# Alternating SBUF-held and DRAM-held chunks in the statistics and final phases, with half the chunks kept and a single-loop `over_chunks`

A Trainium2 kernel in raw Bass, reviewed for correctness before it was run.

## The reference

~~~python
import numpy as np
import jax
import jax.numpy as jnp
def _softmax(x, axis=-1):
    return jax.nn.softmax(x, axis=axis)
def _gelu(x):
    return jax.nn.gelu(x, approximate=True)
def _silu(x):
    return jax.nn.silu(x)
def _sigmoid(x):
    return jax.nn.sigmoid(x)
def _layernorm(x, axis=-1, eps=1e-05):
    m = jnp.mean(x, axis=axis, keepdims=True)
    v = jnp.var(x, axis=axis, keepdims=True)
    return (x - m) / jnp.sqrt(v + eps)
def _scatter_add(tgt, idx, src, axis=0):
    return tgt.at[idx].add(src)
def _segment_sum(src, seg, n):
    return jax.ops.segment_sum(src, seg, n)
kernel_name = 'mk_gnn_resnorm_d2_gnn_r64_693cf9'
def setup_inputs(seed: int=0):
    np.random.seed(seed)
    _w = jnp.asarray
    def _rec_inputs():
        import jax
        import jax.numpy as jnp
        _gk = jax.random.key(seed)
        x = -0.000202 + 1 * jax.random.normal(jax.random.fold_in(_gk, 1), (100000, 64), jnp.float32)
        src = jax.random.randint(jax.random.fold_in(_gk, 2), (50000,), 0, 100000, jnp.int32)
        dst = jnp.minimum((100000 * jax.random.uniform(jax.random.fold_in(_gk, 3), (50000,)) ** 2.0).astype(jnp.int32), 99999)
        _o = jnp.argsort(dst, stable=True)
        src = src[_o]
        dst = dst[_o]
        edge_type_64 = jax.random.randint(jax.random.fold_in(_gk, 13), (50000,), 0, 64, jnp.int32)
        edge_weight1 = jax.random.uniform(jax.random.fold_in(_gk, 14), (50000, 1), jnp.float32, 0.0, 0.999998)
        return (x, src, dst, edge_type_64, edge_weight1)
    x, src, dst, edge_type_64, edge_weight1 = _rec_inputs()
    def _L0_gnn_setup():
        import jax, jax.numpy as jnp
        import numpy as np
        N = 100000
        E = 25000
        D_IN = 64
        D_H = 64
        EPS = 1e-05
        def _sage_conv(x, src, dst, Wl, bl, Wr, n_nodes):
            msg = x[src]
            agg = jax.ops.segment_sum(msg, dst, num_segments=n_nodes)
            deg = jax.ops.segment_sum(jnp.ones((src.shape[0], 1), x.dtype), dst, num_segments=n_nodes)
            agg = agg / jnp.maximum(deg, 1.0)
            return agg @ Wl.T + bl + x @ Wr.T
        def _layer_norm(h, g, b):
            mu = jnp.mean(h, axis=-1, keepdims=True)
            var = jnp.mean(jnp.square(h - mu), axis=-1, keepdims=True)
            return (h - mu) * jax.lax.rsqrt(var + EPS) * g + b
        key = jax.random.key(seed)
        ks = jax.random.split(key, 12)
        x = jax.random.normal(ks[0], (N, D_IN), dtype=jnp.float32)
        edge_index = jax.random.randint(ks[1], (2, E), 0, N, dtype=jnp.int32)
        s1 = 1.0 / np.sqrt(D_IN)
        s2 = 1.0 / np.sqrt(D_H)
        return {'x': x, 'edge_index': edge_index, 'W1l': jax.random.uniform(ks[2], (D_H, D_IN), jnp.float32, -s1, s1), 'b1l': jnp.zeros((D_H,), jnp.float32), 'W1r': jax.random.uniform(ks[3], (D_H, D_IN), jnp.float32, -s1, s1), 'g1': jnp.ones((D_H,), jnp.float32), 'beta1': jnp.zeros((D_H,), jnp.float32), 'W2l': jax.random.uniform(ks[4], (D_H, D_H), jnp.float32, -s2, s2), 'b2l': jnp.zeros((D_H,), jnp.float32), 'W2r': jax.random.uniform(ks[5], (D_H, D_H), jnp.float32, -s2, s2), 'g2': jnp.ones((D_H,), jnp.float32), 'beta2': jnp.zeros((D_H,), jnp.float32)}
    _L0_gnn_all = _L0_gnn_setup()
    _L0_gnn_in = {k: v for k, v in _L0_gnn_all.items() if k in ('W1l', 'b1l', 'W1r', 'g1', 'beta1', 'W2l', 'b2l', 'W2r', 'g2', 'beta2')}
    del _L0_gnn_all
    def _L1_gnn_setup():
        import jax, jax.numpy as jnp
        import numpy as np
        N_NODES = 50000
        N_EDGES = 25000
        IN_F = 64
        OUT_F = 64
        NUM_RELS = 64
        NUM_BASES = 64
        BN_EPS = 1e-05
        key = jax.random.key(seed)
        ks = jax.random.split(key, 12)
        node_feats = jax.random.normal(ks[0], (N_NODES, IN_F), dtype=jnp.float32)
        src = jax.random.randint(ks[1], (N_EDGES,), 0, N_NODES, dtype=jnp.int32)
        dst = jax.random.randint(ks[2], (N_EDGES,), 0, N_NODES, dtype=jnp.int32)
        etype = jax.random.randint(ks[3], (N_EDGES,), 0, NUM_RELS, dtype=jnp.int32)
        norm = jax.random.uniform(ks[4], (N_EDGES, 1), dtype=jnp.float32)
        basis = jax.random.normal(ks[5], (NUM_BASES, IN_F, OUT_F), dtype=jnp.float32) * (1.0 / np.sqrt(IN_F))
        comp = jax.random.normal(ks[6], (NUM_RELS, NUM_BASES), dtype=jnp.float32) * (1.0 / np.sqrt(NUM_BASES))
        bias = jnp.zeros((OUT_F,), dtype=jnp.float32)
        res_w = jax.random.normal(ks[7], (OUT_F, IN_F), dtype=jnp.float32) * (1.0 / np.sqrt(IN_F))
        res_b = jnp.zeros((OUT_F,), dtype=jnp.float32)
        gamma = jnp.ones((OUT_F,), dtype=jnp.float32)
        beta = jnp.zeros((OUT_F,), dtype=jnp.float32)
        return {'node_feats': node_feats, 'src': src, 'dst': dst, 'etype': etype, 'norm': norm, 'basis': basis, 'comp': comp, 'bias': bias, 'res_w': res_w, 'res_b': res_b, 'gamma': gamma, 'beta': beta}
    _L1_gnn_all = _L1_gnn_setup()
    _L1_gnn_in = {k: v for k, v in _L1_gnn_all.items() if k in ('basis', 'comp', 'bias', 'res_w', 'res_b', 'gamma', 'beta')}
    del _L1_gnn_all
    return {'x': x, 'src': src, 'dst': dst, 'edge_type_64': edge_type_64, 'edge_weight1': edge_weight1, 'L0_gnn_W1l': _L0_gnn_in['W1l'], 'L0_gnn_b1l': _L0_gnn_in['b1l'], 'L0_gnn_W1r': _L0_gnn_in['W1r'], 'L0_gnn_g1': _L0_gnn_in['g1'], 'L0_gnn_beta1': _L0_gnn_in['beta1'], 'L0_gnn_W2l': _L0_gnn_in['W2l'], 'L0_gnn_b2l': _L0_gnn_in['b2l'], 'L0_gnn_W2r': _L0_gnn_in['W2r'], 'L0_gnn_g2': _L0_gnn_in['g2'], 'L0_gnn_beta2': _L0_gnn_in['beta2'], 'L1_gnn_basis': _L1_gnn_in['basis'], 'L1_gnn_comp': _L1_gnn_in['comp'], 'L1_gnn_bias': _L1_gnn_in['bias'], 'L1_gnn_res_w': _L1_gnn_in['res_w'], 'L1_gnn_res_b': _L1_gnn_in['res_b'], 'L1_gnn_gamma': _L1_gnn_in['gamma'], 'L1_gnn_beta': _L1_gnn_in['beta']}
def reference(x, src, dst, edge_type_64, edge_weight1, L0_gnn_W1l, L0_gnn_b1l, L0_gnn_W1r, L0_gnn_g1, L0_gnn_beta1, L0_gnn_W2l, L0_gnn_b2l, L0_gnn_W2r, L0_gnn_g2, L0_gnn_beta2, L1_gnn_basis, L1_gnn_comp, L1_gnn_bias, L1_gnn_res_w, L1_gnn_res_b, L1_gnn_gamma, L1_gnn_beta):
    import jax
    import jax.numpy as jnp
    def _L0_gnn_ref(x, edge_index, W1l, b1l, W1r, g1, beta1, W2l, b2l, W2r, g2, beta2):
        import jax, jax.numpy as jnp
        import numpy as np
        N = 100000
        E = 25000
        D_IN = 64
        D_H = 64
        EPS = 1e-05
        def _sage_conv(x, src, dst, Wl, bl, Wr, n_nodes):
            msg = x[src]
            agg = jax.ops.segment_sum(msg, dst, num_segments=n_nodes)
            deg = jax.ops.segment_sum(jnp.ones((src.shape[0], 1), x.dtype), dst, num_segments=n_nodes)
            agg = agg / jnp.maximum(deg, 1.0)
            return agg @ Wl.T + bl + x @ Wr.T
        def _layer_norm(h, g, b):
            mu = jnp.mean(h, axis=-1, keepdims=True)
            var = jnp.mean(jnp.square(h - mu), axis=-1, keepdims=True)
            return (h - mu) * jax.lax.rsqrt(var + EPS) * g + b
        src, dst = (edge_index[0], edge_index[1])
        n = x.shape[0]
        h = _sage_conv(x, src, dst, W1l, b1l, W1r, n)
        h = jax.nn.relu(_layer_norm(h, g1, beta1))
        res = h
        h = _sage_conv(h, src, dst, W2l, b2l, W2r, n)
        h = jax.nn.relu(_layer_norm(h, g2, beta2))
        return h + res
    def _L1_gnn_ref(node_feats, src, dst, etype, norm, basis, comp, bias, res_w, res_b, gamma, beta):
        import jax, jax.numpy as jnp
        import numpy as np
        N_NODES = 50000
        N_EDGES = 25000
        IN_F = 64
        OUT_F = 64
        NUM_RELS = 64
        NUM_BASES = 64
        BN_EPS = 1e-05
        N = node_feats.shape[0]
        R = comp.shape[0]
        W = jnp.einsum('rb,bio->rio', comp, basis)
        msg = node_feats[src] * norm
        seg = etype.astype(jnp.int32) * N + dst
        s = jax.ops.segment_sum(msg, seg, num_segments=R * N)
        s = s.reshape(R, N, -1)
        h = jnp.einsum('rni,rio->no', s, W) + bias
        h = jax.nn.relu(h)
        res = jax.nn.relu(node_feats @ res_w.T + res_b)
        y = h + res
        mean = jnp.mean(y, axis=0)
        var = jnp.var(y, axis=0)
        return (y - mean) * jax.lax.rsqrt(var + BN_EPS) * gamma + beta
    edge_index = jnp.stack([src, dst])
    x = _layernorm(x + _L0_gnn_ref(x, edge_index, L0_gnn_W1l, L0_gnn_b1l, L0_gnn_W1r, L0_gnn_g1, L0_gnn_beta1, L0_gnn_W2l, L0_gnn_b2l, L0_gnn_W2r, L0_gnn_g2, L0_gnn_beta2), axis=-1)
    x = _layernorm(x + _L1_gnn_ref(x, src, dst, edge_type_64, edge_weight1, L1_gnn_basis, L1_gnn_comp, L1_gnn_bias, L1_gnn_res_w, L1_gnn_res_b, L1_gnn_gamma, L1_gnn_beta), axis=-1)
    return x
_drawn_inputs = setup_inputs
def setup_inputs(seed=0):
    import zlib
    import numpy as np
    out = dict(_drawn_inputs(seed))
    spreads = {'L0_gnn_b1l': (0.0, 0.1),
     'L0_gnn_g1': (1.0, 0.2),
     'L0_gnn_beta1': (0.0, 0.1),
     'L0_gnn_b2l': (0.0, 0.1),
     'L0_gnn_g2': (1.0, 0.2),
     'L0_gnn_beta2': (0.0, 0.1),
     'L1_gnn_bias': (0.0, 0.1),
     'L1_gnn_res_b': (0.0, 0.1),
     'L1_gnn_gamma': (1.0, 0.2),
     'L1_gnn_beta': (0.0, 0.1)}
    factors = {}
    for name, (base, spread) in spreads.items():
        noise = np.random.default_rng([zlib.crc32(name.encode()), seed]).standard_normal(out[name].shape)
        drawn = base * np.exp(spread * noise) if base else spread * noise
        out[name] = jnp.asarray(drawn.astype(out[name].dtype))
    for name, factor in factors.items():
        out[name] = (out[name] * factor).astype(out[name].dtype)
    return out
~~~

## The kernel before

This version passed the check below.

Parts that the change does not touch are left out, as marked.

~~~python
import concourse.bass as bass
from concourse import mybir
from contextlib import ExitStack
N = 100000
E = 50000
D = 64
R = 64
B = 64
EPS = 1e-5
P = 128
TILES = -(-E // (8 * P)) * 8
LAST_TILE = E // P
LAST_ROWS = E - LAST_TILE * P
BLOCKS = 4
TB = TILES // BLOCKS
SUPERS = TILES // 8
HALF = P // 2
RTILES = -(-(E // HALF + R) // 16) * 8
HB = -(-2 * RTILES // P)
RSUPERS = RTILES // 8
RTB = RTILES // BLOCKS
J = 16
CH = P * J
CHUNKS = -(-N // CH)
PLAST = (N - (CHUNKS - 1) * CH) // J
assert PLAST * J == N - (CHUNKS - 1) * CH and CHUNKS == SUPERS and TILES % 8 == 0
KEEP = 20
assert KEEP % 4 == 0
TRASH = N
DUMP = N + 1
TROWS = CHUNKS * CH
assert TROWS >= DUMP + 2 * P
fp32 = mybir.dt.float32
bf16 = mybir.dt.bfloat16
i32 = mybir.dt.int32
ALU = mybir.AluOpType
ACT = mybir.ActivationFunctionType
AX = mybir.AxisListType
ds = bass.ds
VECS = ["b1", "g1", "be1", "b2", "g2", "be2", "bias", "res_b", "gamma", "beta"]
class Scope:
    def __init__(self, nc, tag):
        self.nc, self.tag, self.stack, self.sems = nc, tag, ExitStack(), []
    def sb(self, name, shape, dt=fp32):
        return self.stack.enter_context(self.nc.sbuf_tensor(f"{self.tag}_{name}", shape, dt))
    def ps(self, name, shape, dt=fp32):
        return self.stack.enter_context(self.nc.psum_tensor(f"{self.tag}_{name}", shape, dt))
    def sem(self, name):
        self.sems.append(self.nc.alloc_semaphore(f"{self.tag}_{name}"))
# ... lines 50 to 54 left out
    def __exit__(self, *error):
# ... lines 56 to 59 left out
        return False
def tile_rows(tensor, first, count, partitions=P, each=J):
    return tensor[ds(first, count), :].rearrange("(p j) d -> p (j d)", j=each)
def bc(ap, shape, axis):
    return ap.unsqueeze(axis).to_broadcast(shape)
class Chain:
    def __init__(self, eng, sem):
        self.eng, self.sem, self.n = eng, sem, 0
    def __call__(self, ins):
        self.n += 1
        ins.then_inc(self.sem, 1)
        self.eng.wait_ge(self.sem, self.n)
class Persistent:
    def __init__(self, s):
# ... lines 74 to 109 left out
def setup_phase(nc, g, sort, io, dr, t1_filled):
    s = Scope(nc, "su")
    with s:
# ... lines 113 to 160 left out
        def _(sp):
            sp.wait_ge(rows_padded, 4)
            full = 3 * TB * P
            for k, name in enumerate(["src", "dst", "edge_type_64", "edge_weight1"]):
                flat = io[name] if k < 3 else io[name].rearrange("e o -> (e o)")
                rows = rows_i[:, k] if k < 3 else rows_f[:, 3]
                sp.dma_start(rows[:, 0:3, :],
                             flat[0:full].rearrange("(b r p) -> r b p", b=3, p=P)).then_inc(edges_loaded, 16)
                rest = LAST_TILE - 3 * TB
                sp.dma_start(rows[0:rest, 3, :],
                             flat[full:full + rest * P].rearrange("(r p) -> r p", p=P)).then_inc(edges_loaded, 16)
                sp.dma_start(rows[rest:rest + 1, 3, 0:LAST_ROWS],
                             flat[full + rest * P:E].rearrange("(r p) -> r p", p=LAST_ROWS)).then_inc(edges_loaded, 16)
            for k, name in enumerate(["L0_gnn_W1l", "L0_gnn_W2l", "L0_gnn_W1r", "L0_gnn_W2r", "L1_gnn_res_w"]):
                for h in range(2):
# ... lines 176 to 183 left out
            for k, name in enumerate(["L0_gnn_g1", "L0_gnn_beta1", "L0_gnn_g2", "L0_gnn_beta2"]):
                for h in range(2):
                    sp.dma_start(g.gcols[h * D:(h + 1) * D, k:k + 1], io[name].unsqueeze(1)).then_inc(stored, 16)
            sp.wait_ge(recpad_set, 2)
            sp.dma_start(dr["recs"].rearrange("(p t) f -> p (t f)", p=P),
                         recpad[:, :, :].rearrange("p t f -> p (t f)")).then_inc(stored, 16)
            sp.wait_ge(rows_converted, 1)
            sp.dma_start(dr["dst1"].rearrange("(b r p) -> r b p", b=BLOCKS, p=P),
                         rows_f[:, 1]).then_inc(stored, 16)
            sp.wait_ge(rel_copied, 8)
            for h in range(2):
                sp.dma_start(dr["wrel"].rearrange("(r h i) o -> h r (i o)", h=2, i=D)[h],
                             wrel[:, :]).then_inc(stored, 16)
            sp.wait_ge(types_made, 1)
            with nc.allow_non_contiguous_dma(reason="some small words, once"):
                sp.dma_start(dr["htype"].rearrange("(b p) -> p b", p=P), htype_i[:, :]).then_inc(stored, 16)
            sp.wait_ge(stored, 16 * 13)
        @block.gpsimd
        def _(pool):
# ... lines 203 to 214 left out
            nc.gpsimd.iota(g.dumpcol[:, :], [[P, 2]], base=DUMP, channel_multiplier=1,
                           allow_small_or_imprecise_dtypes=True).then_inc(consts_made, 1)
        @block.tensor
        def _(pe):
# ... lines 219 to 234 left out
            for k in range(8):
                if k >= 1:
                    pe.wait_ge(rel_copied, k)
                nc.tensor.matmul(ps_rel[:, :], compT[:, :], basis[:, k * 512:(k + 1) * 512],
                                 start=True, stop=True).then_inc(rel_made, 1)
            for q in range(4):
                pe.wait_ge(onehot_made, q + 1)
# ... lines 242 to 246 left out
        def _(act):
            act.wait_ge(zero_set, 1)
            with act.Fori(0, CHUNKS) as c:
                act.dma_start(tile_rows(dr["t1"], c * CH, CH), g.zero[:, :]).then_inc(t1_filled, 16)
            act.wait_ge(comp_turned, 1)
            nc.scalar.copy(compT[:, :], ps_ct[:, :]).then_inc(comp_copied, 1)
# ... lines 253 to 317 left out
def edge_phase(nc, g, tag, x, dst_rows, srcidx, dcol, ddump, table, width, wst, lin_out, wblk, lin_bias, supers,
# ... lines 319 to 324 left out
    with s:
        XD = 0 if relation else D
# ... lines 327 to 334 left out
        Z = 2 if relation else 1
# ... lines 336 to 399 left out
        def _(sp):
# ... lines 401 to 417 left out
            def body(c, at):
                for q in range(4):
# ... lines 420 to 423 left out
                    if q == 1 and fill is not None and parts(at):
                        sp.dma_start(tile_rows(fill[0], c * CH, CH), fill[1]).then_inc(filled, 16)
            over_supers(sp, body)
            if fill is not None:
                sp.wait_ge(filled, 16 * CHUNKS)
        @block.gpsimd
        def _(pool):
# ... lines 431 to 444 left out
            if table_filled is not None:
                pool.wait_ge(table_filled, 16 * CHUNKS)
            def body(c, at):
                for q in range(4):
# ... lines 449 to 466 left out
        def _(dve):
            nc.vector.memset((xb if relation else xg)[:, :, :, :], 0.0).then_inc(xg_zeroed, 1)
            def stage_gather(c, q, used):
                grp = 4 * c + q
                if used:
                    dve.wait_ge(gathered[q], 32 * c)
                nc.vector.tensor_copy(gidx[:, q, :], srcidx[:, ds(2 * grp, 2)]).then_inc(gidx_ready, 1)
            def select(c, q, used):
                grp = 4 * c + q
# ... lines 476 to 490 left out
            def place(c, h):
# ... lines 492 to 502 left out
                dve.wait_ge(masked, b + 1)
                nc.vector.tensor_reduce(sort.pos[:, ds(4 * b, 4)], work[:, :, :], AX.X, ALU.add).then_inc(placed, 1)
            def add_other(c, at):
                n = parts(at)
# ... lines 507 to 658 left out
        def _(act):
# ... lines 660 to 710 left out
                        if x0 is not None:
                            act.wait_ge(xc_summed, c + 1)
                        act.wait_ge(turned, 2 * c + 2)
                        load_rows(c + 1, at + 1)
                    if q == 3 and x0 is not None and parts(at + 1):
                        act.wait_ge(xc_summed, c + 1)
                        load_other(c + 1, at + 1)
            over_supers(act, body)
            if parts(last_super):
                act.wait_ge(lin_done, 2 * CHUNKS)
                act.dma_start(chunk(lin_out, CHUNKS - 1, CHUNKS - 1), lf[0:PLAST, :]).then_inc(lin_stored, 16)
            act.wait_ge(lin_stored, 16 * (CHUNKS - kept_chunks))
            if x0 is not None:
                act.wait_ge(xc_ready, CHUNKS)
                store_sums(CHUNKS - 1, CHUNKS - 1)
                act.wait_ge(xc_stored, 16 * CHUNKS)
DEEP = 4
PEEL = 3 * DEEP
def over_chunks(eng, stages, keep=0):
    deepest = max(lag for _, lag in stages)
    def step(s, j, fixed, kept):
        for stage, lag in stages:
            if fixed and not 0 <= s - lag < CHUNKS:
                continue
            n = PLAST if fixed and s - lag == CHUNKS - 1 else P
            age = s - lag if fixed else PEEL
            if keep and fixed:
                kept = s - lag < keep
            stage(s - lag, (j - lag) % DEEP, n, age, *([kept] if keep else []))
    def peeled(a, b):
        for t in range(a, b):
            step(t, t % DEEP, True, False)
    def looped(a, b, kept):
        with eng.Fori(a // DEEP, b // DEEP) as k:
            for j in range(DEEP):
                step(DEEP * k + j, j, False, kept)
    peeled(0, PEEL)
    if keep:
        looped(PEEL, keep, True)
        peeled(keep, keep + PEEL)
        looped(keep + PEEL, CHUNKS - 1, False)
    else:
        looped(PEEL, CHUNKS - 1, False)
    peeled(CHUNKS - 1, CHUNKS + deepest)
def wide(ap, n, row=D):
    return ap[0:n, :].rearrange("p (j d) -> p j d", d=row)
class RecordScatter:
    def __init__(self, nc, g, s, table, first_tile):
        self.nc, self.g, self.table, self.first_tile = nc, g, table, first_tile
        self.idx = s.sb("rec_idx", [P, DEEP, 4], i32)
        self.val = s.sb("rec_val", [P, DEEP, 4, 4])
        self.staged = s.sem("rec_staged")
        self.landed = [s.sem(f"rec_landed{j}") for j in range(DEEP)]
        self.tick = s.sem("rec_tick")
        self.lots = [0] * DEEP
    def tiles(self, c):
        return [k for k in range(4) if not isinstance(c, int) or self.first_tile + 4 * c + k <= LAST_TILE]
    def stage(self, eng):
        def run(c, j, n, age):
            if age >= DEEP:
                eng.wait_ge(self.landed[j], self.done(c, j))
            cols = ds(4 * c + self.first_tile, 4)
            self.nc.vector.tensor_copy(self.idx[:, j, :], self.g.posidx[:, cols])
# ... lines 774 to 789 left out
    def wait_all(self, pool):
        for j in range(DEEP):
            chunks = [c for c in range(CHUNKS) if c % DEEP == j]
            pool.wait_ge(self.landed[j], 16 * sum(len(self.tiles(c)) for c in chunks))
def norm_phase1(nc, g, table, lin, h_out, recs):
    s = Scope(nc, "n1")
    with s:
        W = J * (D + 1)
# ... lines 798 to 816 left out
        def _(sp):
            def load(c, j, n, age):
                if age >= DEEP:
                    sp.wait_ge(summed, c - DEEP + 1)
                sp.dma_start(tin[0:n, j, :], tile_rows(table, c * CH, n * J)).then_inc(loaded[j], 16)
                sp.dma_start(rin[0:n, j, :], tile_rows(lin, c * CH, n * J)).then_inc(loaded[j], 16)
            def store(c, j, n, age):
                sp.wait_ge(h_ready, c + 1)
                sp.dma_start(tile_rows(h_out, c * CH, n * J), out[0:n, j, :]).then_inc(stored[j], 16)
            over_chunks(sp, [(load, 0), (store, 6)])
            for j in range(DEEP):
                sp.wait_ge(stored[j], 16 * len(range(j, CHUNKS, DEEP)))
        @block.vector
        def _(dve):
            def degree(c, j, n, age):
                dve.wait_ge(loaded[j], full(c, j, 32))
                nc.vector.tensor_scalar(deg[0:n, j, :], wide(tin[:, j, :], n, D + 1)[:, :, D], 1.0, None,
                                        ALU.max).then_inc(d1, 1)
            def invert(c, j, n, age):
                dve.wait_ge(d1, c + 1)
                nc.vector.reciprocal(g.inv[0:n, ds(c * J, J)], deg[0:n, j, :]).then_inc(inverted, 1)
            def divide(c, j, n, age):
                dve.wait_ge(inverted, c + 1)
                if age >= DEEP:
                    dve.wait_ge(turned, c - DEEP + 1)
                nc.vector.tensor_tensor(wide(a[:, j, :], n), wide(tin[:, j, :], n, D + 1)[:, :, 0:D],
                                        bc(g.inv[0:n, ds(c * J, J)], [n, J, D], 2), ALU.mult).then_inc(divided, 1)
            def add_lin(c, j, n, age):
                dve.wait_ge(divided, c + 1)
                nc.vector.tensor_tensor(a[0:n, j, :], a[0:n, j, :], rin[0:n, j, :], ALU.add).then_inc(summed, 1)
            def variance(c, j, n, age):
                dve.wait_ge(squared, c + 1)
                nc.vector.tensor_reduce(var[0:n, j, :], wide(sq[:, j % 2, :], n), AX.X, ALU.add).then_inc(reduced, 1)
            def invert_root(c, j, n, age):
                dve.wait_ge(rooted, c + 1)
                nc.vector.reciprocal(var[0:n, j, :], var[0:n, j, :]).then_inc(rsigma, 1)
            def scale(c, j, n, age):
                dve.wait_ge(rsigma, c + 1)
                a3 = wide(a[:, j, :], n)
# ... lines 856 to 877 left out
        def _(act):
            def square(c, j, n, age):
                act.wait_ge(summed, c + 1)
                if age >= 2:
                    act.wait_ge(reduced, c - 1)
                nc.scalar.activation(sq[0:n, j % 2, :], a[0:n, j, :], ACT.Square).then_inc(squared, 1)
            def root(c, j, n, age):
                act.wait_ge(reduced, c + 1)
                nc.scalar.activation(var[0:n, j, :], var[0:n, j, :], ACT.Sqrt, bias=g.eps[0:n, :],
                                     scale=1.0 / D).then_inc(rooted, 1)
            def clip(c, j, n, age):
                act.wait_ge(turned, c + 1)
                if age >= 2:
                    act.wait_ge(back, c - 1)
                nc.scalar.activation(ht[:, j % 2, :, 0:n], ps_t[j % 2][:, :, 0:n], ACT.Relu, bias=g.gcols[:, 1:2],
                                     scale=g.gcols[:, 0:1]).then_inc(clipped, 1)
            def copy_out(c, j, n, age):
                act.wait_ge(back, c + 1)
                if age >= DEEP:
                    act.wait_ge(stored[j], full(c, j, 16) - 16)
                nc.scalar.copy(out[0:n, j, :].rearrange("p (k b) -> p k b", b=P),
                               ps_h[j % 2][0:n, :, :]).then_inc(h_ready, 1)
            over_chunks(act, [(root, 1), (square, 0), (clip, 2), (copy_out, 3)])
        @block.gpsimd
        def _(pool):
            over_chunks(pool, [(rec.scatter(pool), 0)])
            rec.wait_all(pool)
def full(c, j, each):
    return each * ((c - j) // DEEP + 1) if isinstance(c, int) else each // DEEP * (c - j) + each
def norm_phase2(nc, g, table, lin, xc, x1_out, recs):
    s = Scope(nc, "n2")
    with s:
        W = J * D
# ... lines 911 to 933 left out
        def _(sp):
            def load(c, j, n, age):
                if age >= DEEP:
                    sp.wait_ge(summed, c - DEEP + 1)
                sp.dma_start(tin[0:n, j, :], tile_rows(table, c * CH, n * J)).then_inc(loaded[j], 16)
                sp.dma_start(rin[0:n, j, :], tile_rows(lin, c * CH, n * J)).then_inc(loaded[j], 16)
            def load_x(c, j, n, age):
                if age >= DEEP:
                    sp.wait_ge(joined, c - DEEP + 1)
                sp.dma_start(xin[0:n, j, :], tile_rows(xc, c * CH, n * J)).then_inc(x_loaded[j], 16)
            def store(c, j, n, age):
                sp.wait_ge(out_ready, c + 1)
                sp.dma_start(tile_rows(x1_out, c * CH, n * J), out[0:n, j, :]).then_inc(stored[j], 16)
            over_chunks(sp, [(load, 0), (load_x, 1), (store, 8)])
            for j in range(DEEP):
                sp.wait_ge(stored[j], 16 * len(range(j, CHUNKS, DEEP)))
        @block.gpsimd
        def _(pool):
            def add_lin(c, j, n, age):
                pool.wait_ge(divided, c + 1)
                nc.gpsimd.tensor_tensor(a[0:n, j, :], a[0:n, j, :], rin[0:n, j, :], ALU.add).then_inc(summed, 1)
            over_chunks(pool, [(add_lin, 0), (rec.scatter(pool), 0)])
            rec.wait_all(pool)
        @block.vector
        def _(dve):
            def divide(c, j, n, age):
                dve.wait_ge(loaded[j], full(c, j, 32))
                if age >= DEEP:
                    dve.wait_ge(turned, c - DEEP + 1)
                nc.vector.tensor_tensor(wide(a[:, j, :], n), wide(tin[:, j, :], n),
                                        bc(g.inv[0:n, ds(c * J, J)], [n, J, D], 2), ALU.mult).then_inc(divided, 1)
            def variance(c, j, n, age):
                dve.wait_ge(squared, c + 1)
                nc.vector.tensor_reduce(var[0:n, j, :], wide(sq[:, j % 2, :], n), AX.X, ALU.add).then_inc(reduced, 1)
            def invert_root(c, j, n, age):
                dve.wait_ge(rooted, c + 1)
                nc.vector.reciprocal(var[0:n, j, :], var[0:n, j, :]).then_inc(rsigma, 1)
            def scale(c, j, n, age):
                dve.wait_ge(rsigma, c + 1)
                a3 = wide(a[:, j, :], n)
                nc.vector.tensor_tensor(a3, a3, bc(var[0:n, j, :], [n, J, D], 2), ALU.mult).then_inc(scaled, 1)
            def join(c, j, n, age):
                dve.wait_ge(back, c + 1)
                dve.wait_ge(x_loaded[j], full(c, j, 16))
                if age >= DEEP:
                    dve.wait_ge(stored[j], full(c, j, 16) - 16)
                nc.vector.tensor_tensor(out[0:n, j, :].rearrange("p (k b) -> p k b", b=P), ps_h[j % 2][0:n, :, :],
                                        xin[0:n, j, :].rearrange("p (k b) -> p k b", b=P),
# ... lines 982 to 1015 left out
        def _(act):
            def square(c, j, n, age):
                act.wait_ge(summed, c + 1)
                if age >= 2:
                    act.wait_ge(reduced, c - 1)
                nc.scalar.activation(sq[0:n, j % 2, :], a[0:n, j, :], ACT.Square).then_inc(squared, 1)
            def root(c, j, n, age):
                act.wait_ge(reduced, c + 1)
                nc.scalar.activation(var[0:n, j, :], var[0:n, j, :], ACT.Sqrt, bias=g.eps[0:n, :],
                                     scale=1.0 / D).then_inc(rooted, 1)
            def clip(c, j, n, age):
                act.wait_ge(turned, c + 1)
                if age >= 2:
                    act.wait_ge(back, c - 1)
                nc.scalar.activation(ht[:, j % 2, :, 0:n], ps_t[j % 2][:, :, 0:n], ACT.Relu, bias=g.gcols[:, 3:4],
                                     scale=g.gcols[:, 2:3]).then_inc(clipped, 1)
            def square2(c, j, n, age):
                act.wait_ge(joined, c + 1)
# ... lines 1034 to 1036 left out
            def root2(c, j, n, age):
                act.wait_ge(reduced2, c + 1)
                nc.scalar.activation(var2[0:n, j, :], var2[0:n, j, :], ACT.Sqrt, bias=g.eps[0:n, :],
                                     scale=1.0 / D).then_inc(rooted2, 1)
            over_chunks(act, [(root2, 5), (root, 2), (clip, 3), (square, 1), (square2, 4)])
def reload_phase(nc, g, recs, dst2, type_rows):
    s = Scope(nc, "re")
    with s:
# ... lines 1045 to 1053 left out
        def _(sp):
# ... lines 1055 to 1058 left out
            sp.wait_ge(copied, 1)
            sp.dma_start(dst2.rearrange("(b r p) -> r b p", b=BLOCKS, p=P), rows[:, :, :]).then_inc(stored, 16)
            sp.wait_ge(stored, 16)
        @block.vector
        def _(dve):
# ... lines 1064 to 1067 left out
            dve.wait_ge(types_loaded, 16)
            nc.vector.tensor_copy(g.wrow[:, :], htype[:, :, 0]).then_inc(steps, 1)
            dve.wait_ge(steps, 2)
            nc.vector.tensor_tensor(g.wrow[:, :], g.wrow[:, :], htype[:, :, 1], ALU.add)
            dve.wait_ge(steps, 1)
            nc.vector.tensor_tensor(g.ddump2[:, :].rearrange("p (g j) -> p g j", j=2),
                                    bc(g.dumpcol[:, :], [P, RTILES // 2, 2], 1),
                                    g.dcol2[:, :].rearrange("p (g j) -> p g j", j=2), ALU.subtract)
        @block.tensor
        def _(pe):
            pe.wait_ge(steps, 1)
            for b in range(BLOCKS):
                last = nc.tensor.transpose(ps_rows[:, b, :], g.dcol2[:, b * RTB:(b + 1) * RTB], g.ident[:, :])
            last.then_inc(turned, 1)
        @block.scalar
        def _(act):
            act.wait_ge(turned, 1)
            nc.scalar.copy(rows[:, :, :], ps_rows[:, :, :]).then_inc(copied, 1)
def keep_chunk(keep, c):
    return keep[:, ds(c, 1), :].rearrange("p c x -> p (c x)")
def stats_phase(nc, g, table, lin, y_out, keep):
    s = Scope(nc, "st")
    with s:
        W = J * D
        tin = s.sb("tin", [P, DEEP, W])
        rin = s.sb("rin", [P, DEEP, W])
        y = s.sb("y", [P, DEEP, W])
        sq = s.sb("sq", [P, DEEP, W])
        acc = s.sb("acc", [P, W])
        acc2 = s.sb("acc2", [P, W])
        both = s.sb("both", [P, 2, D])
        mean = s.sb("mean", [P, D])
        var = s.sb("var", [P, D])
        m2 = s.sb("m2", [P, D])
        shift2 = s.sb("shift2", [P, 2, D])
        ps_sum = s.ps("ps_sum", [P, 2, D])
        ps_shift = s.ps("ps_shift", [P, P])
        t_loaded = [s.sem(f"t_loaded{j}") for j in range(DEEP)]
        r_loaded = [s.sem(f"r_loaded{j}") for j in range(DEEP)]
        stored = [s.sem(f"stored{j}") for j in range(DEEP)]
        cleared, clipped, y_ready, squared = s.sem("cleared"), s.sem("clipped"), s.sem("y_ready"), s.sem("squared")
        acc_added, acc2_added = s.sem("acc_added"), s.sem("acc2_added")
        folded, totalled, rooted, steps = s.sem("folded"), s.sem("totalled"), s.sem("rooted"), s.sem("steps")
        act_tick = s.sem("act_tick")
        var_ready, shift_ready, shift_turned = s.sem("var_ready"), s.sem("shift_ready"), s.sem("shift_turned")
        block = s.block()
        @block.sync
        def _(sp):
            def load(c, j, n, age, kept):
                if age >= DEEP:
                    sp.wait_ge(y_ready, c - DEEP + 1)
                sp.dma_start(tin[0:n, j, :], tile_rows(table, c * CH, n * J)).then_inc(t_loaded[j], 16)
                if not kept:
                    sp.dma_start(rin[0:n, j, :], tile_rows(lin, c * CH, n * J)).then_inc(r_loaded[j], 16)
            def store(c, j, n, age, kept):
                if kept:
                    return
                sp.wait_ge(y_ready, c + 1)
                sp.dma_start(tile_rows(y_out, c * CH, n * J), y[0:n, j, :]).then_inc(stored[j], 16)
            over_chunks(sp, [(load, 0), (store, 2)], KEEP)
            for j in range(DEEP):
                sp.wait_ge(stored[j], 16 * len(range(KEEP + j, CHUNKS, DEEP)))
        @block.scalar
        def _(act):
            def clip(c, j, n, age, kept):
                if not kept:
                    act.wait_ge(r_loaded[j], full(c - KEEP, j, 16))
                lin_rows = keep_chunk(keep, c) if kept else rin[0:n, j, :]
                nc.scalar.activation(lin_rows, lin_rows, ACT.Relu).then_inc(clipped, 1)
            def square(c, j, n, age, kept):
                act.wait_ge(y_ready, c + 1)
                if age >= DEEP:
                    act.wait_ge(acc2_added, c - DEEP + 2)
                y_rows = keep_chunk(keep, c) if kept else y[0:n, j, :]
                if kept:
                    act.sem_inc(act_tick, 1)
                nc.scalar.activation(sq[0:n, j, :], y_rows, ACT.Square).then_inc(squared, 1)
            over_chunks(act, [(clip, 0), (square, 1)], KEEP)
            act.wait_ge(var_ready, 1)
            nc.scalar.activation(var[:, :], var[:, :], ACT.Sqrt, bias=g.eps[:, :], scale=1.0).then_inc(rooted, 1)
        @block.gpsimd
        def _(pool):
            nc.gpsimd.memset(acc2[:, :], 0.0).then_inc(acc2_added, 1)
            def add_squares(c, j, n, age):
                pool.wait_ge(squared, c + 1)
                pool.wait_ge(acc2_added, c + 1)
                nc.gpsimd.tensor_tensor(acc2[0:n, :], acc2[0:n, :], sq[0:n, j, :], ALU.add).then_inc(acc2_added, 1)
            over_chunks(pool, [(add_squares, 1)])
        @block.vector
        def _(dve):
            nc.vector.memset(acc[:, :], 0.0).then_inc(acc_added, 1)
            def make_y(c, j, n, age, kept):
                dve.wait_ge(t_loaded[j], full(c, j, 16))
                dve.wait_ge(clipped, c + 1)
                if not kept and not (isinstance(c, int) and c < KEEP + DEEP):
                    dve.wait_ge(stored[j], full(c - KEEP, j, 16) - 16)
                    dve.wait_ge(acc_added, c - DEEP + 2)
                    dve.wait_ge(squared, c - DEEP + 1)
                lin_rows, y_rows = [keep_chunk(keep, c)] * 2 if kept else [rin[0:n, j, :], y[0:n, j, :]]
                nc.vector.scalar_tensor_tensor(y_rows, tin[0:n, j, :], 0.0, lin_rows, ALU.max,
                                               ALU.add).then_inc(y_ready, 1)
            def add(c, j, n, age, kept):
                dve.wait_ge(y_ready, c + 1)
                dve.wait_ge(acc_added, c + 1)
                y_rows = keep_chunk(keep, c) if kept else y[0:n, j, :]
                nc.vector.tensor_tensor(acc[0:n, :], acc[0:n, :], y_rows, ALU.add).then_inc(acc_added, 1)
            over_chunks(dve, [(make_y, 0), (add, 1)], KEEP)
            step = Chain(dve, steps)
            dve.wait_ge(acc_added, CHUNKS + 1)
            dve.wait_ge(acc2_added, CHUNKS + 1)
            nc.vector.tensor_reduce(both[:, 0, :], acc[:, :].rearrange("p (j d) -> p d j", d=D), AX.X, ALU.add)
            nc.vector.tensor_reduce(both[:, 1, :], acc2[:, :].rearrange("p (j d) -> p d j", d=D), AX.X,
                                    ALU.add).then_inc(folded, 1)
            dve.wait_ge(totalled, 1)
            step(nc.vector.tensor_scalar(mean[:, :], ps_sum[:, 0, :], 1.0 / N, None, ALU.mult))
            step(nc.vector.tensor_tensor(m2[:, :], mean[:, :], mean[:, :], ALU.mult))
            nc.vector.scalar_tensor_tensor(var[:, :], ps_sum[:, 1, :], 1.0 / N, m2[:, :], ALU.mult,
                                           ALU.subtract).then_inc(var_ready, 1)
            dve.wait_ge(rooted, 1)
            step(nc.vector.reciprocal(m2[:, :], var[:, :]))
            step(nc.vector.tensor_tensor(g.bnab[:, 0, :], g.vec("gamma"), m2[:, :], ALU.mult))
            step(nc.vector.tensor_tensor(mean[:, :], mean[:, :], g.bnab[:, 0, :], ALU.mult))
            for h in range(2):
                last = nc.vector.tensor_tensor(shift2[:, h, :], g.vec("beta"), mean[:, :], ALU.subtract)
            last.then_inc(shift_ready, 1)
# ... lines 1193 to 1195 left out
        def _(pe):
            pe.wait_ge(folded, 1)
            nc.tensor.matmul(ps_sum[:, :, :], g.onesf[:, :], both[:, :, :], start=True, stop=True).then_inc(totalled, 1)
            pe.wait_ge(shift_ready, 1)
            nc.tensor.transpose(ps_shift[:, :], shift2[:, :, :].rearrange("p h d -> p (h d)"),
                                g.ident[:, :]).then_inc(shift_turned, 1)
def final_phase(nc, g, x1, y, out_dram, keep):
    s = Scope(nc, "fi")
    with s:
        W = J * D
        xin = s.sb("xin", [P, DEEP, W])
        a = s.sb("a", [P, DEEP, W])
        at = s.sb("at", [P, 2, J // 2, P])
        sq = s.sb("sq", [P, 2, W])
        out = s.sb("out", [P, DEEP, W])
        var = s.sb("var", [P, DEEP, J])
        ps_t = [s.ps(f"ps_t{k}", [P, J // 2, P]) for k in range(2)]
        ps_c = [s.ps(f"ps_c{k}", [P, J // 2, P]) for k in range(2)]
        y_loaded = [s.sem(f"y_loaded{j}") for j in range(DEEP)]
        x_loaded = [s.sem(f"x_loaded{j}") for j in range(DEEP)]
        stored = [s.sem(f"stored{j}") for j in range(DEEP)]
        gained, joined, turned, copied = s.sem("gained"), s.sem("joined"), s.sem("turned"), s.sem("copied")
        centred, squared, reduced = s.sem("centred"), s.sem("squared"), s.sem("reduced")
        rooted, rsigma, out_ready = s.sem("rooted"), s.sem("rsigma"), s.sem("out_ready")
        block = s.block()
        @block.sync
        def _(sp):
            def load(c, j, n, age, kept):
                if age >= DEEP:
                    sp.wait_ge(turned, c - DEEP + 1)
                if not kept:
                    sp.dma_start(a[0:n, j, :], tile_rows(y, c * CH, n * J)).then_inc(y_loaded[j], 16)
                sp.dma_start(xin[0:n, j, :], tile_rows(x1, c * CH, n * J)).then_inc(x_loaded[j], 16)
            def store(c, j, n, age, kept):
                sp.wait_ge(out_ready, c + 1)
                sp.dma_start(tile_rows(out_dram, c * CH, n * J), out[0:n, j, :]).then_inc(stored[j], 16)
            over_chunks(sp, [(load, 0), (store, 6)], KEEP)
            for j in range(DEEP):
                sp.wait_ge(stored[j], 16 * len(range(j, CHUNKS, DEEP)))
        @block.gpsimd
        def _(pool):
            def join(c, j, n, age):
                pool.wait_ge(x_loaded[j], full(c, j, 16))
                pool.wait_ge(gained, c + 1)
                nc.gpsimd.tensor_tensor(a[0:n, j, :], a[0:n, j, :], xin[0:n, j, :], ALU.add).then_inc(joined, 1)
            over_chunks(pool, [(join, 1)])
        @block.vector
        def _(dve):
            def gain(c, j, n, age, kept):
                if kept and age >= DEEP:
                    dve.wait_ge(turned, c - DEEP + 1)
                if not kept:
                    dve.wait_ge(y_loaded[j], full(c - KEEP, j, 16))
                y_rows = keep_chunk(keep, c).rearrange("p (j d) -> p j d", d=D) if kept else wide(a[:, j, :], n)
                nc.vector.tensor_tensor(wide(a[:, j, :], n), y_rows, bc(g.bnab[0:n, 0, :], [n, J, D], 1),
                                        ALU.mult).then_inc(gained, 1)
            def variance(c, j, n, age, kept):
                dve.wait_ge(squared, c + 1)
                nc.vector.tensor_reduce(var[0:n, j, :], wide(sq[:, j % 2, :], n), AX.X, ALU.add).then_inc(reduced, 1)
            def invert_root(c, j, n, age, kept):
                dve.wait_ge(rooted, c + 1)
                nc.vector.reciprocal(var[0:n, j, :], var[0:n, j, :]).then_inc(rsigma, 1)
            def scale(c, j, n, age, kept):
                dve.wait_ge(rsigma, c + 1)
                if age >= DEEP:
                    dve.wait_ge(stored[j], full(c, j, 16) - 16)
                nc.vector.tensor_tensor(wide(out[:, j, :], n),
                                        ps_c[j % 2][0:n, :, :].rearrange("p k (i d) -> p (k i) d", d=D),
                                        bc(var[0:n, j, :], [n, J, D], 2), ALU.mult).then_inc(out_ready, 1)
            over_chunks(dve, [(variance, 4), (gain, 0), (invert_root, 4), (scale, 4)], KEEP)
        @block.tensor
        def _(pe):
            def turn(c, j, n, age):
                pe.wait_ge(joined, c + 1)
                if age >= 2:
                    pe.wait_ge(copied, c - 1)
                for k in range(J // 2):
                    last = nc.tensor.transpose(ps_t[j % 2][:, k, 0:n], a[0:n, j, k * P:(k + 1) * P],
                                               g.ident[0:n, 0:n])
                last.then_inc(turned, 1)
            def centre(c, j, n, age):
                pe.wait_ge(copied, c + 1)
                if age >= 2:
                    pe.wait_ge(out_ready, c - 1)
                for k in range(J // 2):
                    last = nc.tensor.matmul(ps_c[j % 2][0:n, k, :], at[:, j % 2, k, 0:n], g.wblk[:, 3, :],
                                            start=True, stop=True)
                last.then_inc(centred, 1)
            over_chunks(pe, [(centre, 3), (turn, 2)])
        @block.scalar
        def _(act):
            def shift_turned(c, j, n, age):
# ... lines 1288 to 1290 left out
                nc.scalar.activation(at[:, j % 2, :, 0:n], ps_t[j % 2][:, :, 0:n], ACT.Identity,
                                     bias=g.shiftcol[:, :]).then_inc(copied, 1)
            def square(c, j, n, age):
                act.wait_ge(centred, c + 1)
                if age >= 2:
# ... lines 1296 to 1298 left out
            def root(c, j, n, age):
                act.wait_ge(reduced, c + 1)
                nc.scalar.activation(var[0:n, j, :], var[0:n, j, :], ACT.Sqrt, bias=g.eps[0:n, :],
                                     scale=1.0 / D).then_inc(rooted, 1)
            over_chunks(act, [(root, 4), (square, 3), (shift_turned, 2)])
def gnn_kernel(nc, io, out):
    def table(name, shape, dt=fp32):
        return nc.dram_tensor(name, shape, dt).ap()
# ... lines 1307 to 1337 left out
_INS = ["x", "src", "dst", "edge_type_64", "edge_weight1", "L0_gnn_W1l", "L0_gnn_b1l", "L0_gnn_W1r", "L0_gnn_g1",
        "L0_gnn_beta1", "L0_gnn_W2l", "L0_gnn_b2l", "L0_gnn_W2r", "L0_gnn_g2", "L0_gnn_beta2", "L1_gnn_basis",
        "L1_gnn_comp", "L1_gnn_bias", "L1_gnn_res_w", "L1_gnn_res_b", "L1_gnn_gamma", "L1_gnn_beta"]
def kernel(**inputs):
# ... lines 1342 to 1347 left out
    for name in _INS:
        a = _np.ascontiguousarray(inputs[name])
        arrays[f"in_{name}_dram"] = a
        io[name] = nc.dram_tensor(f"in_{name}_dram", a.shape, _mybir.dt.from_np(a.dtype), kind="ExternalInput").ap()
    out = nc.dram_tensor("out_0_dram", (N, D), _mybir.dt.float32, kind="ExternalOutput").ap()
# ... lines 1353 to 1356 left out
~~~

## The change

The number of `lin` chunks held in SBUF rises from 20 to `CHUNKS // 2`, and the statistics and final phases now visit kept and unkept chunks alternately instead of all kept ones first. Odd visits take a kept chunk and even visits take one from DRAM, so DMA load is spread evenly over the phase. Because the parity of the visit equals the parity of the slot `j`, the choice is static inside the loop, and `over_chunks` shrinks to one peel, one loop and one tail. `rin` and `y` need only two slots each, which pays for the larger `keep` buffer in the statistics phase.

~~~diff
--- before.py
+++ after.py
@@ -23,10 +23,10 @@
 CH = P * J
 CHUNKS = -(-N // CH)
 PLAST = (N - (CHUNKS - 1) * CH) // J
 assert PLAST * J == N - (CHUNKS - 1) * CH and CHUNKS == SUPERS and TILES % 8 == 0
-KEEP = 20
-assert KEEP % 4 == 0
+KEEP = CHUNKS // 2
+assert CHUNKS == 2 * KEEP + 1
 TRASH = N
 DUMP = N + 1
 TROWS = CHUNKS * CH
 assert TROWS >= DUMP + 2 * P
@@ -725,34 +725,23 @@
                 store_sums(CHUNKS - 1, CHUNKS - 1)
                 act.wait_ge(xc_stored, 16 * CHUNKS)
 DEEP = 4
 PEEL = 3 * DEEP
-def over_chunks(eng, stages, keep=0):
+def over_chunks(eng, stages):
     deepest = max(lag for _, lag in stages)
-    def step(s, j, fixed, kept):
+    def step(s, j, fixed):
         for stage, lag in stages:
             if fixed and not 0 <= s - lag < CHUNKS:
                 continue
             n = PLAST if fixed and s - lag == CHUNKS - 1 else P
-            age = s - lag if fixed else PEEL
-            if keep and fixed:
-                kept = s - lag < keep
-            stage(s - lag, (j - lag) % DEEP, n, age, *([kept] if keep else []))
-    def peeled(a, b):
-        for t in range(a, b):
-            step(t, t % DEEP, True, False)
-    def looped(a, b, kept):
-        with eng.Fori(a // DEEP, b // DEEP) as k:
-            for j in range(DEEP):
-                step(DEEP * k + j, j, False, kept)
-    peeled(0, PEEL)
-    if keep:
-        looped(PEEL, keep, True)
-        peeled(keep, keep + PEEL)
-        looped(keep + PEEL, CHUNKS - 1, False)
-    else:
-        looped(PEEL, CHUNKS - 1, False)
-    peeled(CHUNKS - 1, CHUNKS + deepest)
+            stage(s - lag, (j - lag) % DEEP, n, s - lag if fixed else PEEL)
+    for t in range(PEEL):
+        step(t, t % DEEP, True)
+    with eng.Fori(PEEL // DEEP, (CHUNKS - 1) // DEEP) as k:
+        for j in range(DEEP):
+            step(DEEP * k + j, j, False)
+    for t in range(CHUNKS - 1, CHUNKS + deepest):
+        step(t, t % DEEP, True)
 def wide(ap, n, row=D):
     return ap[0:n, :].rearrange("p (j d) -> p j d", d=row)
 class RecordScatter:
     def __init__(self, nc, g, s, table, first_tile):
@@ -1082,17 +1071,21 @@
         @block.scalar
         def _(act):
             act.wait_ge(turned, 1)
             nc.scalar.copy(rows[:, :, :], ps_rows[:, :, :]).then_inc(copied, 1)
-def keep_chunk(keep, c):
-    return keep[:, ds(c, 1), :].rearrange("p c x -> p (c x)")
+def is_kept(j):
+    return j % 2 == 1
+def first_row(c, j):
+    return c * (CH // 2) + (-(CH // 2) if is_kept(j) else KEEP * CH)
+def kept_rows(keep, c):
+    return keep[:, :, :].rearrange("p c x -> p (c x)")[:, ds(c * (J * D // 2) - J * D // 2, J * D)]
 def stats_phase(nc, g, table, lin, y_out, keep):
     s = Scope(nc, "st")
     with s:
         W = J * D
         tin = s.sb("tin", [P, DEEP, W])
-        rin = s.sb("rin", [P, DEEP, W])
-        y = s.sb("y", [P, DEEP, W])
+        rin = s.sb("rin", [P, DEEP // 2, W])
+        y = s.sb("y", [P, DEEP // 2, W])
         sq = s.sb("sq", [P, DEEP, W])
         acc = s.sb("acc", [P, W])
         acc2 = s.sb("acc2", [P, W])
         both = s.sb("both", [P, 2, D])
@@ -1112,38 +1105,38 @@
         var_ready, shift_ready, shift_turned = s.sem("var_ready"), s.sem("shift_ready"), s.sem("shift_turned")
         block = s.block()
         @block.sync
         def _(sp):
-            def load(c, j, n, age, kept):
+            def load(c, j, n, age):
                 if age >= DEEP:
                     sp.wait_ge(y_ready, c - DEEP + 1)
-                sp.dma_start(tin[0:n, j, :], tile_rows(table, c * CH, n * J)).then_inc(t_loaded[j], 16)
-                if not kept:
-                    sp.dma_start(rin[0:n, j, :], tile_rows(lin, c * CH, n * J)).then_inc(r_loaded[j], 16)
-            def store(c, j, n, age, kept):
-                if kept:
+                sp.dma_start(tin[0:n, j, :], tile_rows(table, first_row(c, j), n * J)).then_inc(t_loaded[j], 16)
+                if not is_kept(j):
+                    sp.dma_start(rin[0:n, j // 2, :], tile_rows(lin, first_row(c, j), n * J)).then_inc(r_loaded[j], 16)
+            def store(c, j, n, age):
+                if is_kept(j):
                     return
                 sp.wait_ge(y_ready, c + 1)
-                sp.dma_start(tile_rows(y_out, c * CH, n * J), y[0:n, j, :]).then_inc(stored[j], 16)
-            over_chunks(sp, [(load, 0), (store, 2)], KEEP)
-            for j in range(DEEP):
-                sp.wait_ge(stored[j], 16 * len(range(KEEP + j, CHUNKS, DEEP)))
+                sp.dma_start(tile_rows(y_out, first_row(c, j), n * J), y[0:n, j // 2, :]).then_inc(stored[j], 16)
+            over_chunks(sp, [(load, 0), (store, 2)])
+            for j in range(0, DEEP, 2):
+                sp.wait_ge(stored[j], 16 * len(range(j, CHUNKS, DEEP)))
         @block.scalar
         def _(act):
-            def clip(c, j, n, age, kept):
-                if not kept:
-                    act.wait_ge(r_loaded[j], full(c - KEEP, j, 16))
-                lin_rows = keep_chunk(keep, c) if kept else rin[0:n, j, :]
+            def clip(c, j, n, age):
+                if not is_kept(j):
+                    act.wait_ge(r_loaded[j], full(c, j, 16))
+                lin_rows = kept_rows(keep, c) if is_kept(j) else rin[0:n, j // 2, :]
                 nc.scalar.activation(lin_rows, lin_rows, ACT.Relu).then_inc(clipped, 1)
-            def square(c, j, n, age, kept):
+            def square(c, j, n, age):
                 act.wait_ge(y_ready, c + 1)
                 if age >= DEEP:
                     act.wait_ge(acc2_added, c - DEEP + 2)
-                y_rows = keep_chunk(keep, c) if kept else y[0:n, j, :]
-                if kept:
+                y_rows = kept_rows(keep, c) if is_kept(j) else y[0:n, j // 2, :]
+                if is_kept(j):
                     act.sem_inc(act_tick, 1)
                 nc.scalar.activation(sq[0:n, j, :], y_rows, ACT.Square).then_inc(squared, 1)
-            over_chunks(act, [(clip, 0), (square, 1)], KEEP)
+            over_chunks(act, [(clip, 0), (square, 1)])
             act.wait_ge(var_ready, 1)
             nc.scalar.activation(var[:, :], var[:, :], ACT.Sqrt, bias=g.eps[:, :], scale=1.0).then_inc(rooted, 1)
         @block.gpsimd
         def _(pool):
@@ -1155,24 +1148,24 @@
             over_chunks(pool, [(add_squares, 1)])
         @block.vector
         def _(dve):
             nc.vector.memset(acc[:, :], 0.0).then_inc(acc_added, 1)
-            def make_y(c, j, n, age, kept):
+            def make_y(c, j, n, age):
                 dve.wait_ge(t_loaded[j], full(c, j, 16))
                 dve.wait_ge(clipped, c + 1)
-                if not kept and not (isinstance(c, int) and c < KEEP + DEEP):
-                    dve.wait_ge(stored[j], full(c - KEEP, j, 16) - 16)
+                if not is_kept(j) and age >= DEEP:
+                    dve.wait_ge(stored[j], full(c, j, 16) - 16)
                     dve.wait_ge(acc_added, c - DEEP + 2)
                     dve.wait_ge(squared, c - DEEP + 1)
-                lin_rows, y_rows = [keep_chunk(keep, c)] * 2 if kept else [rin[0:n, j, :], y[0:n, j, :]]
+                lin_rows, y_rows = [kept_rows(keep, c)] * 2 if is_kept(j) else [rin[0:n, j // 2, :], y[0:n, j // 2, :]]
                 nc.vector.scalar_tensor_tensor(y_rows, tin[0:n, j, :], 0.0, lin_rows, ALU.max,
                                                ALU.add).then_inc(y_ready, 1)
-            def add(c, j, n, age, kept):
+            def add(c, j, n, age):
                 dve.wait_ge(y_ready, c + 1)
                 dve.wait_ge(acc_added, c + 1)
-                y_rows = keep_chunk(keep, c) if kept else y[0:n, j, :]
+                y_rows = kept_rows(keep, c) if is_kept(j) else y[0:n, j // 2, :]
                 nc.vector.tensor_tensor(acc[0:n, :], acc[0:n, :], y_rows, ALU.add).then_inc(acc_added, 1)
-            over_chunks(dve, [(make_y, 0), (add, 1)], KEEP)
+            over_chunks(dve, [(make_y, 0), (add, 1)])
             step = Chain(dve, steps)
             dve.wait_ge(acc_added, CHUNKS + 1)
             dve.wait_ge(acc2_added, CHUNKS + 1)
             nc.vector.tensor_reduce(both[:, 0, :], acc[:, :].rearrange("p (j d) -> p d j", d=D), AX.X, ALU.add)
@@ -1219,18 +1212,18 @@
         rooted, rsigma, out_ready = s.sem("rooted"), s.sem("rsigma"), s.sem("out_ready")
         block = s.block()
         @block.sync
         def _(sp):
-            def load(c, j, n, age, kept):
+            def load(c, j, n, age):
                 if age >= DEEP:
                     sp.wait_ge(turned, c - DEEP + 1)
-                if not kept:
-                    sp.dma_start(a[0:n, j, :], tile_rows(y, c * CH, n * J)).then_inc(y_loaded[j], 16)
-                sp.dma_start(xin[0:n, j, :], tile_rows(x1, c * CH, n * J)).then_inc(x_loaded[j], 16)
-            def store(c, j, n, age, kept):
+                if not is_kept(j):
+                    sp.dma_start(a[0:n, j, :], tile_rows(y, first_row(c, j), n * J)).then_inc(y_loaded[j], 16)
+                sp.dma_start(xin[0:n, j, :], tile_rows(x1, first_row(c, j), n * J)).then_inc(x_loaded[j], 16)
+            def store(c, j, n, age):
                 sp.wait_ge(out_ready, c + 1)
-                sp.dma_start(tile_rows(out_dram, c * CH, n * J), out[0:n, j, :]).then_inc(stored[j], 16)
-            over_chunks(sp, [(load, 0), (store, 6)], KEEP)
+                sp.dma_start(tile_rows(out_dram, first_row(c, j), n * J), out[0:n, j, :]).then_inc(stored[j], 16)
+            over_chunks(sp, [(load, 0), (store, 6)])
             for j in range(DEEP):
                 sp.wait_ge(stored[j], 16 * len(range(j, CHUNKS, DEEP)))
         @block.gpsimd
         def _(pool):
@@ -1240,30 +1233,30 @@
                 nc.gpsimd.tensor_tensor(a[0:n, j, :], a[0:n, j, :], xin[0:n, j, :], ALU.add).then_inc(joined, 1)
             over_chunks(pool, [(join, 1)])
         @block.vector
         def _(dve):
-            def gain(c, j, n, age, kept):
-                if kept and age >= DEEP:
+            def gain(c, j, n, age):
+                if is_kept(j) and age >= DEEP:
                     dve.wait_ge(turned, c - DEEP + 1)
-                if not kept:
-                    dve.wait_ge(y_loaded[j], full(c - KEEP, j, 16))
-                y_rows = keep_chunk(keep, c).rearrange("p (j d) -> p j d", d=D) if kept else wide(a[:, j, :], n)
+                if not is_kept(j):
+                    dve.wait_ge(y_loaded[j], full(c, j, 16))
+                y_rows = kept_rows(keep, c).rearrange("p (j d) -> p j d", d=D) if is_kept(j) else wide(a[:, j, :], n)
                 nc.vector.tensor_tensor(wide(a[:, j, :], n), y_rows, bc(g.bnab[0:n, 0, :], [n, J, D], 1),
                                         ALU.mult).then_inc(gained, 1)
-            def variance(c, j, n, age, kept):
+            def variance(c, j, n, age):
                 dve.wait_ge(squared, c + 1)
                 nc.vector.tensor_reduce(var[0:n, j, :], wide(sq[:, j % 2, :], n), AX.X, ALU.add).then_inc(reduced, 1)
-            def invert_root(c, j, n, age, kept):
+            def invert_root(c, j, n, age):
                 dve.wait_ge(rooted, c + 1)
                 nc.vector.reciprocal(var[0:n, j, :], var[0:n, j, :]).then_inc(rsigma, 1)
-            def scale(c, j, n, age, kept):
+            def scale(c, j, n, age):
                 dve.wait_ge(rsigma, c + 1)
                 if age >= DEEP:
                     dve.wait_ge(stored[j], full(c, j, 16) - 16)
                 nc.vector.tensor_tensor(wide(out[:, j, :], n),
                                         ps_c[j % 2][0:n, :, :].rearrange("p k (i d) -> p (k i) d", d=D),
                                         bc(var[0:n, j, :], [n, J, D], 2), ALU.mult).then_inc(out_ready, 1)
-            over_chunks(dve, [(variance, 4), (gain, 0), (invert_root, 4), (scale, 4)], KEEP)
+            over_chunks(dve, [(variance, 4), (gain, 0), (invert_root, 4), (scale, 4)])
         @block.tensor
         def _(pe):
             def turn(c, j, n, age):
                 pe.wait_ge(joined, c + 1)
~~~

## The check

The check is the build for the chip, then a run in the instruction-level simulator with its race detector on. The run must end, and the outputs must be finite and agree with the reference within bounds. The ways it can end:

A. it passes
B. a data race: two accesses to the same memory (SBUF, PSUM or DRAM) that nothing orders, a PSUM bank conflict among them
C. a semaphore race: a wait that different increments can meet, or an increment or clear that is not ordered with a wait and can change what the wait sees
D. deadlock or hang: instructions wait on each other for ever, whether the build finds the cycle, the simulator stops, or the run times out
E. NaN or inf turns up in an output or on the way
F. wrong values: finite, but they differ from the reference by more than the check allows
G. a read of memory that was never written or still holds another tile's data, or an access out of bounds
H. the build refuses the kernel: no space, an operand or instruction that the hardware rules do not allow, or a check of the builder such as low-precision accumulation
I. the chip stops the program with an error

## The review, before the run

**Mapping.** `CHUNKS` = 49, `KEEP` = 24, `PLAST` = 106, and the new assert 49 == 2·24+1 holds.
- For odd c, `first_row` gives (c−1)·1024, which is row chunk (c−1)/2. Visits 1..47 cover chunks 0..23.
- For even c it gives c·1024 + 49152, which is chunk 24 + c/2. Visits 0..48 cover chunks 24..48.
- Every row chunk is visited once. The short chunk is visit 48, which starts at 98304 and covers 106·16 = 1696 rows. It is even, so no kept chunk is partial.
- `kept_rows` starts at (c−1)·512, which is old slot (c−1)/2. At c = 47 it ends at 24576 = 24·1024, exactly the end of `keep`.

**Loop.** `Fori(3, 12)` runs s = 12..47 and the tail starts at 48. In the loop c = 4k + j − lag and the slot is `(j - lag) % DEEP`, so c and j share parity for every lag. All stages now take four arguments, including those that previously took `kept`.

**Stats, `tin` and `rin`.** The load waits for `y_ready` ≥ c−3, so `make_y` of c−4 has finished. That also implies its clip. `rin` slot `j // 2` serves only c ≡ 0 or only c ≡ 2 mod 4, so the reuse distance is still 4.

**Stats, `y` with two slots.** Before rewriting a slot, `make_y` waits on three things:
- `stored[j]` at `full(c, j, 16) - 16`, the store of c−4;
- `acc_added` ≥ c−2, the add of c−4, since the memset contributes one;
- `squared` ≥ c−3, the square of c−4.

All three readers are covered. The guard `age >= DEEP` skips only first uses.

**Stats, `keep`.** Each region is clipped, then rewritten after `clipped`, then read after `y_ready`. It is never reused within the phase.

**Stats, `sq`.** ACT waits for `acc2_added` ≥ c−2, so Pool has consumed c−4.

**Counts.** Each even `stored[j]`, `r_loaded[j]` and `y_loaded[j]` gets 16 at every visit of that j, so `full(c, j, 16)` is right without the old `- KEEP`. The closing waits are 13·16 for j=0 and 12·16 for j=2, which match visits 0..48 and 2..46. The odd semaphores of these sets are never waited on.

**Final phase.** Even `a` slots are filled by a DMA that waits for `turned` ≥ c−3. Odd slots are written by `gain` under the same wait. `xin` has the same guard. `join`, `turn`, `centre` and `scale` count visits and do not care which row chunk they hold. Loads of `x1` and stores to `out_dram` use the same `first_row`, so rows stay paired.

**Deadlock.** In the final phase, `gain(s)` on an odd slot needs `turn(s-4)`. `variance(s-4)`, earlier on the same engine, already needs that turn through `centre` and `square`. In stats, `make_y(s)` needs the store of s−4, issued at SP step s−2, whose preceding load needs only `y_ready` ≥ s−5. No cycle exists.

**ACT instructions on `keep`.** The `act_tick` increment still sits before every kept square, and the kept clip still has no wait directly before it. That matches the form that built before.

**Numerics.** Only the order of accumulation changes.

**Least trusted: SBUF space.** `keep` grows from 80 to 96 KiB per partition if it is fp32.
- Stats gives back 8 KiB from `rin` and 8 KiB from `y`, so its total stays about 154 KiB.
- Final has about 64 KiB of its own and rises from 144 to 160 KiB. The Trainium skill page on SBUF gives about 208 KiB usable, so the persistent tensors have some 47 KiB.
- The relation edge phase fills `keep` and also gains 16 KiB. Its allocations and its loop split at `KEEP` are not shown. 24 is still a multiple of 4, as the old assert required. An unseen use of the removed `keep_chunk` would also stop the build.

Chances: A 81%, B 4%, C 1%, D 2%, E 1%, F 2%, G 1%, H 7%, I 1%.
Forecast: A

## The result

The version passed the check.

## Why

The pass settles that the kernel builds, finishes without a detected race and gives values within bounds. The printed lines explain most of it. No variant with a part left out is shown, so each slip below is not run.

**Row mapping.** `CHUNKS` is 49 and `KEEP` is 24. In `first_row`, odd visits 1 to 47 start at (c−1)·1024, which covers row chunks 0 to 23. Even visits 0 to 48 start at 49152 + c·1024, which covers chunks 24 to 48. The 106-partition chunk is visit 48, an even one, so `kept_rows`, which always takes all partitions, never meets a short chunk. Its last slice ends at column 24576, the width of 24 chunks. With kept chunks on even visits there would be 25 of them for 24 places.

**Parity inside the loop.** The choice `j % 2 == 1` is made in Python while c is a loop value. It holds because `step(DEEP * k + j, j, False)` passes c = 4k + j − lag with slot `(j - lag) % DEEP`, and `DEEP` is even, so c and the slot have the same parity.

**The halved `y` and `rin`.** `j // 2` sends slot 0 to place 0 and slot 2 to place 1, so a place is reused after four visits. For `y`, three waits cover its three readers:
- `full(c, j, 16) - 16` on `stored[j]` covers the store of c−4.
- `acc_added` ≥ c−2 covers the add of c−4, as the memset counts one.
- `squared` ≥ c−3 covers the square of c−4.

For `rin`, the load waits for `y_ready` ≥ c−3, which means `make_y` of c−4 has read it. An index of `j % 2` would have put both even slots in place 0, reused after two visits behind waits that reach back four.

**Semaphore counts.** Even slots now load from their first visit on, so the `- KEEP` had to go. Left in, `full(c - KEEP, j, 16)` would ask for 96 too little. The closing waits in the statistics phase are 13·16 for slot 0 and 12·16 for slot 2, equal to the stores issued.

**Progress in the statistics phase.** On DVE, `make_y(s)` waits for the square of s−4. That wait is made only on even visits. On ACT that square follows `clip(s-4)`, which waits for the load of s−4; `clip(s-3)` also stands before it, but it is a kept one and waits for no load. On SP, that load needs only `y_ready` ≥ s−7. The store of s−4 stands behind `load(s-2)`, which needs `y_ready` ≥ s−5. Each chain ends at an earlier `make_y`.

**Progress in the final phase.** On DVE, `scale(c)` runs at step c+4 and waits for the store of c−4. On SP that store is issued at step c+2, behind a load that needs the turn of c−2. On PE, that turn follows `centre(c-3)`, which needs `out_ready` ≥ c−4, an earlier `scale`. The `gain` and loads the turn needs also come earlier.

**Space.** If `keep` is fp32, it gains 16 KiB per partition. The statistics phase gives 16 KiB back through `rin` and `y`; the final phase gives nothing back. The build accepted the total.

**Not settled.** The edge phase's filling of `keep`, its split at `KEEP` and the persistent allocations are left out. That chunks 0 to 23 arrive in the order `kept_rows` expects follows from the correct values, not from a printed line. The purpose of `act_tick` is not shown either.

## On a chip

No run on a chip and no timing is shown, so whether spreading the DRAM traffic over alternate visits saves time is open. For correct loads, the code keeps one semaphore per slot and waits for full multiples of 16 before the slot is loaded again, which is what the Trainium skill page "DMA: Bandwidth & Descriptors" asks for when DMAs are in flight.

## The review in hindsight

The forecast was right. Two steps decided it. The first worked `first_row` and `kept_rows` out to their end values, 98304 and 24576, and saw that the short chunk is "even, so no kept chunk is partial". The second listed the three readers of a `y` place and matched each to its wait: "the store of c−4", "the add of c−4, since the memset contributes one", "the square of c−4". It also checked that `full(c, j, 16)` is right "without the old `- KEEP`", the place where a stale offset would have been easiest to overlook.

One flaw is small but real. "No cycle exists" was declared after two chains. The wait of `scale` on `stored[j]` in the final phase and the path from `make_y` through `squared` and `clip` to a load were not followed, though both are printed. Neither forms a cycle, so the verdict stands.

SBUF space was named as least trusted, with sums that agree with the printed shapes, and held at 7%. The persistent tensors and the edge phase are left out, so the code shown could not have closed that doubt. The build did.

## What to carry to other kernels

When a loop's visiting order is separated from the data's order, work the new index map out at the first, last and short pieces, and check that the short piece falls on a path that handles it. When a buffer loses slots, recompute the reuse distance from the index expression and match every reader of the old contents to a wait that reaches back that far. When a stream's first visit moves, re-derive each semaphore threshold and closing count from the visits that increment it; an offset kept from the old order can leave waits too low, as it would have here.
